# A change to a kernel

A Trainium2 kernel in Tile for eight cores. Each change is traced through the code before it is run; then its result is given, and at the end why.

## The inputs

From the reference program:

~~~python
kernel_name = 'mk_adj_resnorm_d2_adj_64_948a06'
~~~

The reference program's inputs, by name, type and shape, before any split over the cores:

~~~text
x: bfloat16 [128, 128, 64]
adj: bfloat16 [128, 128, 128]
L0_gnn_W1: bfloat16 [128, 192]
L0_gnn_b1: bfloat16 [192]
L0_gnn_W2: bfloat16 [192, 64]
L0_gnn_b2: bfloat16 [64]
L1_gnn_W1: bfloat16 [64, 64]
L1_gnn_b1: bfloat16 [64]
L1_gnn_W2: bfloat16 [64, 64]
L1_gnn_b2: bfloat16 [64]
L1_gnn_W_ih: bfloat16 [192, 64]
L1_gnn_b_ih: bfloat16 [192]
L1_gnn_W_hh: bfloat16 [192, 64]
L1_gnn_b_hh: bfloat16 [192]
~~~

## The kernel

This version passes the check below. Lines that stand in the diff are not repeated here, as marked.

~~~python
import concourse.bass as bass
from concourse import mybir
from concourse.masks import make_identity
from contextlib import ExitStack
F32 = mybir.dt.float32
BF = mybir.dt.bfloat16
# ... lines 7 to 119 stand in the diff
        pwf = pw[:].rearrange("p t g -> p (t g)")
# ... lines 121 to 289 stand in the diff
            nc.tensor.matmul(ht[:, hh, :], hs[:, q, 128 * hh:128 * hh + 128], ident[:], start=True, stop=False)
            nc.tensor.matmul(ht[:, hh, :], hv[:, q, 128 * hh:128 * hh + 128], AVT[g][:, q, :], start=False, stop=True)
# ... lines 292 to 390 stand in the diff
~~~

## The check

Each version is built for the chip and then run in the instruction-level simulator with its race detector on. The run must end, and the outputs must be finite and agree with the reference within bounds. A version can fail by a data race, a semaphore race, a deadlock, NaN or inf, wrong values, a read of memory that it has not written, or a refusal by the build. The simulator fills memory that was never written with NaN and refuses most reads of bytes that still belong to an earlier tile. Tile gives a tile its slot at its first write; tiles of one tag take their slots in the order in which the code first writes them, while other ready work may be reordered; a deadlock over slots is found when the kernel is built.

## Change 1, to the kernel above

~~~diff
--- before.py
+++ after.py
@@ -7,113 +7,141 @@
 ALU = mybir.AluOpType
 ACTF = mybir.ActivationFunctionType
 NB = 16
-G = 4
-NG = NB // G
+SIZES = (2, 4, 4, 4, 2)
+STARTS = (0, 2, 6, 10, 14)
+NG = len(SIZES)
+GM = max(SIZES)
 H = 192
 S1N = 16
 S2N = 8
 V2 = 96
-CD = 3
 MAGIC = 12582912.0
+UO = (0, 2, 4, 1, 3, 5)
+MAXP = ((0, 0), (0, 1), (1, 0), (1, 1), (2, 0))
+ORDER = (("p", 0, 0), ("p", 2, 1), ("p", 0, 1), ("p", 3, 0), ("p", 1, 0), ("p", 3, 1), ("p", 1, 1), ("o", 0), ("p", 2, 0), ("o", 1), ("o", 2))
 def input_shard_spec():
     s = ("core_a", "core_b", "hbm")
     return {"x": (s, None, None), "adj": (s, None, None)}
 def kernel(tc, ins, outs):
     nc = tc.nc
     x, adj, out = ins["x"], ins["adj"], outs[0]
+    SUB, MUL, ADD, MAX = ALU.subtract, ALU.mult, ALU.add, ALU.max
     es0 = ExitStack()
     es = ExitStack()
     fin = es0.enter_context(tc.tile_pool(name="fin", bufs=1))
     pool = lambda name, bufs, **kw: es.enter_context(tc.tile_pool(name=name, bufs=bufs, **kw))
     cst = pool("cst", 1)
     dram = pool("dram", 1, space=bass.MemoryType.DRAM)
-    psD = pool("psD", 2, space=bass.MemoryType.PSUM)
-    psH = pool("psH", 2, space=bass.MemoryType.PSUM)
-    psM = pool("psM", 2, space=bass.MemoryType.PSUM)
+    psD = pool("psD", 4, space=bass.MemoryType.PSUM)
+    psH = pool("psH", 1, space=bass.MemoryType.PSUM)
+    psM = pool("psM", 3, space=bass.MemoryType.PSUM)
     pq = pool("pq", 8)
-    pxp = pool("pxp", 3)
-    rp_ = pool("rp", 12)
+    pxp = pool("pxp", 4)
+    rp_ = pool("rp", 28)
     oh = pool("oh", 2)
     grp = pool("grp", 2)
+    sm = pool("sm", 3)
     adjn = cst.tile([128, NB, 128], BF, name="adjn")
-    xn = cst.tile([128, NB, 64], BF, name="xn")
-    nc.sync.dma_start(out=adjn[:, 0:G, :], in_=adj[0:G].rearrange("b j k -> j b k"))
-    nc.scalar.dma_start(out=xn[:, 0:G, :], in_=x[0:G].rearrange("b n f -> n b f"))
-    w1pq = cst.tile([65, 2, H], BF, name="w1pq")
-    wtmp = cst.tile([64, 2, H], BF, name="wtmp")
-    nc.scalar.dma_start(out=wtmp[:], in_=ins["L0_gnn_W1"].rearrange("(t f) h -> f t h", t=2))
-    nc.vector.memset(w1pq[64:65, 1, :], 0.0)
-    nc.scalar.dma_start(out=w1pq[64:65, 0, :], in_=ins["L0_gnn_b1"][None, :])
-    nc.sync.dma_start(out=adjn[:, G:, :], in_=adj[G:].rearrange("b j k -> j b k"))
-    nc.scalar.dma_start(out=xn[:, G:, :], in_=x[G:].rearrange("b n f -> n b f"))
-    w2 = cst.tile([128, 2, 64], BF, name="w2")
-    nc.vector.memset(w2[:], 0.0)
-    nc.sync.dma_start(out=w2[:, 0, :], in_=ins["L0_gnn_W2"][0:128, :])
-    nc.sync.dma_start(out=w2[0:64, 1, :], in_=ins["L0_gnn_W2"][128:192, :])
-    b2bc = cst.tile([128, 64], BF, name="b2bc")
-    nc.sync.dma_start(out=b2bc[:], in_=ins["L0_gnn_b2"][None, :].broadcast_to([128, 64]))
-    g1 = cst.tile([65, 64], BF, name="g1")
-    nc.sync.dma_start(out=g1[0:64], in_=ins["L1_gnn_W1"][:, :])
-    nc.sync.dma_start(out=g1[64:65], in_=ins["L1_gnn_b1"][None, :])
-    g2 = cst.tile([65, 64], BF, name="g2")
-    nc.sync.dma_start(out=g2[0:64], in_=ins["L1_gnn_W2"][:, :])
-    nc.sync.dma_start(out=g2[64:65], in_=ins["L1_gnn_b2"][None, :])
+    xn = cst.tile([128, NB, 65], BF, name="xn")
+    wt = cst.tile([65, 2, H], BF, name="wt")
+    g0 = SIZES[0]
+    nc.sync.dma_start(out=adjn[:, 0:g0, :], in_=adj[0:g0].rearrange("b j k -> j b k"))
+    nc.scalar.dma_start(out=xn[:, 0:g0, 0:64], in_=x[0:g0].rearrange("b n f -> n b f"))
+    nc.scalar.dma_start(out=wt[0:64], in_=ins["L0_gnn_W1"].rearrange("(t f) h -> f t h", t=2))
+    nc.vector.memset(wt[64:65, 1, :], 0.0)
+    nc.sync.dma_start(out=wt[64:65, 0, :], in_=ins["L0_gnn_b1"][None, :])
+    warm = cst.tile([128, 1], F32, name="warm")
+    nc.vector.memset(warm[:], 0.0)
+    nc.scalar.activation(out=warm[:], in_=warm[:], func=ACTF.Sigmoid)
+    nc.vector.memset(xn[:, :, 64:65], 1.0)
+    for a, e in ((2, 6), (6, NB)):
+        nc.sync.dma_start(out=adjn[:, a:e, :], in_=adj[a:e].rearrange("b j k -> j b k"))
+        nc.sync.dma_start(out=xn[:, a:e, 0:64], in_=x[a:e].rearrange("b n f -> n b f"))
     ident = cst.tile([128, 128], BF, name="ident")
     make_identity(nc, ident[:])
     uinc = cst.tile([128, 128], BF, name="uinc")
     nc.gpsimd.memset(uinc[:], 1.0)
     nc.gpsimd.affine_select(out=uinc[:], in_=uinc[:], pattern=[[1, 128]], compare_op=ALU.is_ge, fill=0.0, base=0, channel_multiplier=-1)
-    ustr = cst.tile([128, 128], BF, name="ustr")
-    nc.vector.tensor_tensor(out=ustr[:], in0=uinc[:], in1=ident[:], op=ALU.subtract)
     iov = cst.tile([128, V2], F32, name="iov")
     nc.gpsimd.iota(iov[:], pattern=[[1, V2]], base=0, channel_multiplier=0, allow_small_or_imprecise_dtypes=True)
-    cof = cst.tile([128, V2], F32, name="cof")
-    nc.vector.tensor_scalar(out=cof[:], in0=iov[:], scalar1=float(S2N), scalar2=float(S1N), op0=ALU.mult, op1=ALU.add)
-    b1s = cst.tile([128, 4, 32], BF, name="b1s")
-    nc.vector.memset(b1s[:], 0.0)
+    ustr = cst.tile([128, 128], BF, name="ustr")
+    nc.vector.tensor_tensor(out=ustr[:], in0=uinc[:], in1=ident[:], op=SUB)
+    ones = cst.tile([128, 1], BF, name="ones")
+    nc.vector.memset(ones[:], 1.0)
+    w1 = cst.tile([65, 2, H], BF, name="w1")
+    nc.vector.scalar_tensor_tensor(out=w1[:, 0, :], in0=wt[:, 0, :], scalar=-1.0, in1=wt[:, 1, :], op0=MUL, op1=SUB)
+    nc.vector.tensor_scalar(out=w1[:, 1, :], in0=wt[:, 1, :], scalar1=-1.0, scalar2=None, op0=MUL)
+    nident = cst.tile([128, 128], BF, name="nident")
+    nc.gpsimd.tensor_scalar(out=nident[:], in0=ident[:], scalar1=-1.0, scalar2=0.0, op0=MUL, op1=ADD)
+    e1 = cst.tile([128, 16, 16, 8], BF, name="e1")
+    for kind, *o in ORDER:
+        if kind == "p":
+            for p in (2 * o[1], 2 * o[1] + 1):
+                t = 4 * p + o[0]
+                nc.gpsimd.tensor_copy(out=e1[:, t], in_=nident[:, 8 * t:8 * t + 8][:, None, :].broadcast_to([128, 16, 8]))
+    e2 = cst.tile([V2, 6, 8, 16], BF, name="e2")
+    for u in UO:
+        nc.gpsimd.tensor_copy(out=e2[:, u], in_=nident[0:V2, 16 * u:16 * u + 16][:, None, :].broadcast_to([V2, 8, 16]))
+    w2 = cst.tile([128, 2, 64], BF, name="w2")
+    b2bc = cst.tile([128, 64], BF, name="b2bc")
+    g1 = cst.tile([65, 65], BF, name="g1")
+    g2 = cst.tile([65, 64], BF, name="g2")
+    wg = cst.tile([128, 256], BF, name="wg")
+    bg = cst.tile([2, 256], BF, name="bg")
+    ones2 = cst.tile([2, 128], BF, name="ones2")
+    cofr = cst.tile([1, GM, V2], BF, name="cofr")
+    b1n = cst.tile([128, 4, 32], BF, name="b1n")
+    b1p = cst.tile([128, 4, 32], BF, name="b1p")
     b2s = cst.tile([128, 2, 32], BF, name="b2s")
-    nc.vector.memset(b2s[:], 0.0)
-    fold = ident[:].rearrange("p (s v) -> p s v", v=8)
-    f8 = cst.tile([128, 8], F32, name="f8")
-    nc.vector.reduce_sum(out=f8[:], in_=ident[:].rearrange("p (s v) -> p v s", v=8), axis=mybir.AxisListType.X)
-    f16 = cst.tile([128, 16], F32, name="f16")
-    nc.vector.reduce_sum(out=f16[:], in_=ident[:].rearrange("p (s v) -> p v s", v=16), axis=mybir.AxisListType.X)
-    for c in range(4):
-        nc.vector.tensor_copy(out=b1s[:, c, 8 * c:8 * c + 8], in_=f8[:])
-    for c in range(2):
-        nc.vector.tensor_copy(out=b2s[:, c, 16 * c:16 * c + 16], in_=f16[:])
-    e1 = cst.tile([128, 16, 16, 8], BF, name="e1")
-    for t in range(16):
-        if t % 4 >= CD:
-            nc.gpsimd.tensor_copy(out=e1[:, t], in_=ident[:, 8 * t:8 * t + 8][:, None, :].broadcast_to([128, 16, 8]))
-    e2 = cst.tile([V2, 6, 8, 16], BF, name="e2")
-    for u in range(6):
-        nc.gpsimd.tensor_copy(out=e2[:, u], in_=ident[0:V2, 16 * u:16 * u + 16][:, None, :].broadcast_to([V2, 8, 16]))
-    half = cst.tile([128, G], F32, name="half")
-    nc.gpsimd.memset(half[:], -0.5)
-    ones = cst.tile([1, 128], BF, name="ones")
-    nc.vector.memset(ones[:], 1.0)
     mds, hsb, hvb = [], [], []
-    for i in range(2):
-        m = cst.tile([128, G, 128], BF, name=f"md{i}")
-        nc.gpsimd.memset(m[:], 0.0)
-        mds.append(m)
-        m = cst.tile([128, G, 256], BF, name=f"hsb{i}")
-        nc.gpsimd.memset(m[:], 0.0)
-        hsb.append(m)
-        m = cst.tile([V2, G, 256], BF, name=f"hvb{i}")
-        nc.gpsimd.memset(m[:], 0.0)
-        hvb.append(m)
-    nc.vector.tensor_tensor(out=w1pq[0:64, 0, :], in0=wtmp[:, 0, :], in1=wtmp[:, 1, :], op=ALU.add)
-    nc.vector.tensor_scalar(out=w1pq[0:64, 0, :], in0=w1pq[0:64, 0, :], scalar1=-1.0, scalar2=None, op0=ALU.mult)
-    nc.vector.tensor_scalar(out=w1pq[0:64, 1, :], in0=wtmp[:, 1, :], scalar1=-1.0, scalar2=None, op0=ALU.mult)
-    wg = cst.tile([128, 256], BF, name="wg")
-    bg = cst.tile([1, 2, 256], BF, name="bg")
-    def gru_weights():
+    ones1 = cst.tile([1, 128], BF, name="ones1")
+    nc.vector.memset(ones1[:], 1.0)
+    nc.vector.tensor_scalar(out=cofr[:], in0=iov[0:1][:, None, :].broadcast_to([1, GM, V2]), scalar1=-float(S2N), scalar2=-float(S1N), op0=MUL, op1=ADD)
+    def late_constants():
+        f8 = cst.tile([128, 8], F32, name="f8")
+        nc.vector.reduce_sum(out=f8[:], in_=ident[:].rearrange("p (s v) -> p v s", v=8), axis=mybir.AxisListType.X)
+        f16 = cst.tile([128, 16], F32, name="f16")
+        nc.vector.reduce_sum(out=f16[:], in_=ident[:].rearrange("p (s v) -> p v s", v=16), axis=mybir.AxisListType.X)
+        nc.vector.memset(b1p[:], 0.0)
+        nc.vector.memset(b2s[:], 0.0)
+        for c in range(4):
+            nc.vector.tensor_copy(out=b1p[:, c, 8 * c:8 * c + 8], in_=f8[:])
+        nc.vector.tensor_scalar(out=b1n[:], in0=b1p[:], scalar1=-1.0, scalar2=None, op0=MUL)
+        for c in range(2):
+            nc.vector.tensor_copy(out=b2s[:, c, 16 * c:16 * c + 16], in_=f16[:])
+        yield
+        for i in range(2):
+            m = cst.tile([128, GM, 128], BF, name=f"md{i}")
+            nc.gpsimd.memset(m[:], 0.0)
+            mds.append(m)
+            m = cst.tile([128, GM, 256], BF, name=f"hsb{i}")
+            nc.gpsimd.memset(m[:, :, H:], 0.0)
+            hsb.append(m)
+            m = cst.tile([V2, GM, 256], BF, name=f"hvb{i}")
+            nc.gpsimd.memset(m[:, :, H:], 0.0)
+            hvb.append(m)
+        yield
+        nc.vector.memset(w2[:], 0.0)
+        nc.sync.dma_start(out=w2[:, 0, :], in_=ins["L0_gnn_W2"][0:128, :])
+        nc.sync.dma_start(out=w2[0:64, 1, :], in_=ins["L0_gnn_W2"][128:192, :])
+        nc.sync.dma_start(out=b2bc[:], in_=ins["L0_gnn_b2"][None, :].broadcast_to([128, 64]))
+        nc.vector.memset(g1[:], 0.0)
+        nc.vector.memset(g1[64:65, 64:65], 1.0)
+        nc.sync.dma_start(out=g1[0:64, 0:64], in_=ins["L1_gnn_W1"][:, :])
+        nc.sync.dma_start(out=g1[64:65, 0:64], in_=ins["L1_gnn_b1"][None, :])
+        nc.sync.dma_start(out=g2[0:64], in_=ins["L1_gnn_W2"][:, :])
+        nc.sync.dma_start(out=g2[64:65], in_=ins["L1_gnn_b2"][None, :])
+        yield
+        nc.vector.memset(ones2[:], 1.0)
+        nc.vector.memset(bg[:], 0.0)
+        nc.sync.dma_start(out=bg[0:1, 0:192], in_=ins["L1_gnn_b_ih"][None, :])
+        nc.sync.dma_start(out=bg[1:2, 0:128], in_=ins["L1_gnn_b_hh"][None, 0:128])
+        nc.sync.dma_start(out=bg[1:2, 192:256], in_=ins["L1_gnn_b_hh"][None, 128:192])
         nc.vector.memset(wg[:], 0.0)
         wstk = cst.tile([96, 2, 128], BF, name="wstk")
         nc.sync.dma_start(out=wstk[:, :, 0:64], in_=ins["L1_gnn_W_ih"].rearrange("(t p) h -> p t h", t=2))
         nc.sync.dma_start(out=wstk[:, :, 64:128], in_=ins["L1_gnn_W_hh"].rearrange("(t p) h -> p t h", t=2))
+        yield
         pw = psM.tile([128, 2, 96], BF, name="pw", tag="m")
         for t in range(2):
             nc.tensor.transpose(pw[:, t, :], wstk[:, t, :], ident[0:96, 0:96])
@@ -121,169 +149,171 @@
         nc.vector.tensor_copy(out=wg[:, 0:128], in_=pwf[:, 0:128])
         nc.vector.tensor_copy(out=wg[0:64, 128:192], in_=pwf[0:64, 128:192])
         nc.vector.tensor_copy(out=wg[64:128, 192:256], in_=pwf[64:128, 128:192])
-        nc.vector.memset(bg[:], 0.0)
-        nc.sync.dma_start(out=bg[:, 0, 0:192], in_=ins["L1_gnn_b_ih"][None, :])
-        nc.sync.dma_start(out=bg[:, 1, 0:128], in_=ins["L1_gnn_b_hh"][None, 0:128])
-        nc.sync.dma_start(out=bg[:, 1, 192:256], in_=ins["L1_gnn_b_hh"][None, 128:192])
-    nx = cst.tile([65, NB, 128], BF, name="nx")
-    nc.vector.memset(nx[64:65], 1.0)
+        yield
     scr = [dram.tile([8, 4, 4, H], BF, name=f"scr{b}") for b in range(NB)]
     outacc = fin.tile([128, NB, 64], BF, name="outacc")
-    P, RPx, NQ, POV, PX = {}, {}, {}, {}, {}
+    every = fin.tile([128, 8, NB, 64], BF, name="every")
+    S, RPx, POV, PX, HT, R = {}, {}, {}, {}, {}, {}
     AT, MT, S1, S2, AM, AVT, NINV, MD = {}, {}, {}, {}, {}, {}, {}, {}
     def prep_p(g):
-        pt = psM.tile([64, G, 128], BF, name="pt", tag="m")
-        for q in range(G):
-            nc.tensor.transpose(pt[:, q, :], xn[:, g * G + q, :], ident[:])
-        nc.scalar.mul(nx[0:64, g * G:(g + 1) * G, :], pt[:], -1.0)
-        for q in range(G):
-            b = g * G + q
+        G, b0 = SIZES[g], STARTS[g]
+        pt = psM.tile([65, GM, 128], BF, name="pt", tag="m")
+        for q in range(G):
+            nc.tensor.transpose(pt[:, q, :], xn[:, b0 + q, :], ident[:])
+        xt = grp.tile([65, GM, 128], BF, name="xtr")
+        nc.scalar.copy(xt[:, 0:G], pt[:, 0:G])
+        yield
+        for q in range(G):
+            b = b0 + q
             pp = psM.tile([128, 2, H], F32, name="pp", tag="m")
-            nc.tensor.matmul(pp[:].rearrange("p t h -> p (t h)"), nx[:, b, :], w1pq[:].rearrange("p t h -> p (t h)"), start=True, stop=True)
+            nc.tensor.matmul(pp[:].rearrange("p t h -> p (t h)"), xt[:, q, :], w1[:].rearrange("p t h -> p (t h)"), start=True, stop=True)
             s = pq.tile([128, 2, H], BF, name="s")
             nc.scalar.copy(s[:], pp[:])
-            P[b] = s
-            for gg in range(4):
-                nc.sync.dma_start(out=scr[b][:].rearrange("v c g h -> g c v h")[gg], in_=s[32 * gg:32 * gg + 32, 0, :])
-            px = pxp.tile([128, CD, 4, H], BF, name="px")
-            nc.sync.dma_start(out=px[:], in_=scr[b][:, 0:CD].rearrange("v c g h -> v (c g h)")[None].broadcast_to([16, 8, CD * 4 * H]))
-            PX[b] = px
-            nq = pq.tile([128, H], BF, name="nq")
-            nc.gpsimd.tensor_scalar(out=nq[:], in0=s[:, 1, :], scalar1=-1.0, scalar2=0.0, op0=ALU.mult, op1=ALU.add)
-            NQ[b] = nq
+            S[b] = s
+            if g > 0:
+                for gg in range(4):
+                    nc.sync.dma_start(out=scr[b][:].rearrange("v c g h -> g c v h")[gg], in_=s[32 * gg:32 * gg + 32, 0, :])
+                px = pxp.tile([128, 10, H], BF, name="px")
+                nc.sync.dma_start(out=px[:], in_=scr[b][:].rearrange("v c g h -> v (c g) h")[:, 0:10].rearrange("v t h -> v (t h)")[None].broadcast_to([16, 8, 10 * H]))
+                PX[b] = px
             rp = pq.tile([128, H], BF, name="rp")
-            nc.vector.tensor_scalar(out=rp[:], in0=s[:, 0, :], scalar1=0.0, scalar2=None, op0=ALU.max)
+            nc.vector.tensor_scalar(out=rp[:], in0=s[:, 0, :], scalar1=-1.0, scalar2=0.0, op0=MUL, op1=MAX)
             RPx[b] = rp
+            yield
     def prep_a(g):
-        an = adjn[:, g * G:(g + 1) * G, :]
-        pa = psM.tile([128, G, 128], BF, name="pa", tag="m")
-        for q in range(G):
-            nc.tensor.transpose(pa[:, q, :], an[:, q, :], ident[:])
-        at = grp.tile([128, G, 128], BF, name="at")
-        nc.scalar.copy(at[:], pa[:])
-        mt = grp.tile([128, G, 128], BF, name="mt")
-        nc.vector.tensor_scalar(out=mt[:], in0=at[:], scalar1=0.0, scalar2=None, op0=ALU.is_gt)
-        mn = grp.tile([128, G, 128], BF, name="mn")
-        nc.vector.tensor_scalar(out=mn[:], in0=an, scalar1=0.0, scalar2=None, op0=ALU.is_gt)
-        pr = psM.tile([128, G, 128], F32, name="pr", tag="m")
-        nc.tensor.matmul(pr[:].rearrange("p a k -> p (a k)"), uinc[:], mt[:].rearrange("p a k -> p (a k)"), start=True, stop=True)
-        r1 = grp.tile([128, G, 128], BF, name="r1")
-        nc.vector.tensor_tensor(out=r1[:], in0=pr[:], in1=mt[:], op=ALU.mult)
-        pn = psM.tile([128, G, 128], F32, name="pn", tag="m")
-        for q in range(G):
-            nc.tensor.matmul(pn[:, q, :], mt[:, q, :], uinc[:], start=True, stop=True)
-        r1n = grp.tile([128, G, 128], BF, name="r1n")
-        nc.vector.tensor_tensor(out=r1n[:], in0=pn[:], in1=mn[:], op=ALU.mult)
-        deg = grp.tile([128, G], F32, name="deg")
-        nc.vector.tensor_copy(out=deg[:], in_=pn[:, :, 127])
-        c1 = grp.tile([128, G], F32, name="c1")
-        nc.vector.tensor_scalar(out=c1[:], in0=deg[:], scalar1=float(S1N), scalar2=1.0 / S2N, op0=ALU.max, op1=ALU.mult)
-        nc.vector.tensor_scalar(out=c1[:], in0=c1[:], scalar1=-(S1N / S2N) + 0.4375, scalar2=MAGIC, op0=ALU.add, op1=ALU.add)
-        cnt = grp.tile([128, G], F32, name="cnt")
-        nc.vector.tensor_scalar(out=cnt[:], in0=c1[:], scalar1=MAGIC, scalar2=None, op0=ALU.subtract)
-        cb = grp.tile([128, G], BF, name="cb")
-        nc.vector.tensor_copy(out=cb[:], in_=cnt[:])
-        ni = grp.tile([128, G], F32, name="ni")
-        nc.vector.tensor_scalar(out=ni[:], in0=cnt[:], scalar1=-float(S2N), scalar2=-float(S1N), op0=ALU.mult, op1=ALU.add)
-        nc.vector.tensor_tensor(out=ni[:], in0=ni[:], in1=deg[:], op=ALU.add)
+        G, b0 = SIZES[g], STARTS[g]
+        pa = psM.tile([128, GM, 128], BF, name="pa", tag="m")
+        for q in range(G):
+            nc.tensor.transpose(pa[:, q, :], adjn[:, b0 + q, :], ident[:])
+        at = grp.tile([128, GM, 128], BF, name="at")
+        mt = grp.tile([128, GM, 128], BF, name="mt")
+        nc.scalar.copy(at[:, 0:G], pa[:, 0:G])
+        if g == 0:
+            nc.vector.tensor_scalar(out=mt[:, 0:G], in0=pa[:, 0:G], scalar1=0.0, scalar2=None, op0=ALU.is_gt)
+        else:
+            nc.vector.tensor_scalar(out=mt[:, 0:G], in0=at[:, 0:G], scalar1=0.0, scalar2=None, op0=ALU.is_gt)
+        yield
+        pr = psM.tile([128, GM, 128], F32, name="pr", tag="m")
+        nc.tensor.matmul(pr[:, 0:G].rearrange("p a k -> p (a k)"), uinc[:], mt[:, 0:G].rearrange("p a k -> p (a k)"), start=True, stop=True)
+        dg = psM.tile([128, 3, GM], F32, name="dg", tag="m")
+        for q in range(G):
+            nc.tensor.matmul(dg[:, 0, q:q + 1], mt[:, q, :], ones[:], start=True, stop=True)
+        d16 = sm.tile([128, GM], F32, name="d16")
+        nc.vector.tensor_scalar(out=d16[:, 0:G], in0=dg[:, 0, 0:G], scalar1=float(S1N), scalar2=None, op0=SUB)
+        c1 = sm.tile([128, GM], F32, name="c1")
+        nc.vector.tensor_scalar(out=c1[:, 0:G], in0=d16[:, 0:G], scalar1=0.0, scalar2=(S2N - 1) / 2.0, op0=MAX, op1=ADD)
+        nc.vector.tensor_scalar(out=c1[:, 0:G], in0=c1[:, 0:G], scalar1=1.0 / S2N, scalar2=MAGIC, op0=MUL, op1=ADD)
+        cb = sm.tile([128, GM], BF, name="cb")
+        nc.vector.tensor_scalar(out=cb[:, 0:G], in0=c1[:, 0:G], scalar1=MAGIC, scalar2=None, op0=SUB)
+        nc.tensor.matmul(dg[:, 1, 0:G], ustr[:], cb[:, 0:G], start=True, stop=True)
+        nc.tensor.matmul(dg[:, 2, 0:G], uinc[:], cb[:, 0:G], start=True, stop=True)
+        r1 = grp.tile([128, GM, 128], BF, name="r1")
+        nc.vector.tensor_tensor(out=r1[:, 0:G], in0=pr[:, 0:G], in1=mt[:, 0:G], op=MUL)
+        ni = sm.tile([128, GM], F32, name="ni")
+        nc.gpsimd.tensor_scalar(out=ni[:, 0:G], in0=cb[:, 0:G], scalar1=-float(S2N), scalar2=0.0, op0=MUL, op1=ADD)
+        nc.gpsimd.tensor_tensor(out=ni[:, 0:G], in0=ni[:, 0:G], in1=d16[:, 0:G], op=ADD)
         NINV[g] = ni
-        stp = psM.tile([128, G], F32, name="stp", tag="m")
-        nc.tensor.matmul(stp[:], ustr[:], cb[:], start=True, stop=True)
-        st = grp.tile([128, G], F32, name="st")
-        nc.vector.tensor_copy(out=st[:], in_=stp[:])
-        en = grp.tile([128, G], F32, name="en")
-        nc.vector.tensor_tensor(out=en[:], in0=st[:], in1=cnt[:], op=ALU.add)
-        st8 = grp.tile([128, G], BF, name="st8")
-        nc.vector.tensor_scalar(out=st8[:], in0=st[:], scalar1=float(S2N), scalar2=None, op0=ALU.mult)
-        a0 = grp.tile([128, G, V2], BF, name="a0")
-        a1 = grp.tile([128, G, V2], BF, name="a1")
+        yield
+        st8 = sm.tile([128, GM], BF, name="st8")
+        nc.vector.tensor_scalar(out=st8[:, 0:G], in0=dg[:, 1, 0:G], scalar1=float(S2N), scalar2=None, op0=MUL)
+        a0 = grp.tile([128, GM, V2], BF, name="a0")
+        a1 = grp.tile([128, GM, V2], BF, name="a1")
         ib = iov[:, None, :].broadcast_to([128, G, V2])
-        nc.vector.tensor_tensor(out=a0[:], in0=ib, in1=st[:, :, None].broadcast_to([128, G, V2]), op=ALU.is_ge)
-        nc.vector.tensor_tensor(out=a1[:], in0=ib, in1=en[:, :, None].broadcast_to([128, G, V2]), op=ALU.is_ge)
-        am = grp.tile([128, G, V2], BF, name="am")
-        nc.vector.tensor_tensor(out=am[:], in0=a0[:], in1=a1[:], op=ALU.subtract)
-        pat = psM.tile([V2, G, 128], BF, name="pat", tag="m")
+        nc.vector.tensor_tensor(out=a0[:, 0:G], in0=ib, in1=dg[:, 1, 0:G, None].broadcast_to([128, G, V2]), op=ALU.is_ge)
+        nc.vector.tensor_tensor(out=a1[:, 0:G], in0=ib, in1=dg[:, 2, 0:G, None].broadcast_to([128, G, V2]), op=ALU.is_ge)
+        am = grp.tile([128, GM, V2], BF, name="am")
+        nc.vector.tensor_tensor(out=am[:, 0:G], in0=a0[:, 0:G], in1=a1[:, 0:G], op=SUB)
+        pn = psM.tile([128, GM, 128], BF, name="pn", tag="m")
+        for q in range(G):
+            nc.tensor.transpose(pn[:, q, :], r1[:, q, :], ident[:])
+        r1n = grp.tile([128, GM, 128], BF, name="r1n")
+        nc.scalar.copy(r1n[:, 0:G], pn[:, 0:G])
+        yield
+        s1 = oh.tile([128, GM * 16, S1N, 8], BF, name="s1")
+        r1v = r1[:, 0:G].rearrange("p q (t v) -> p (q t) v", v=8)
+        for s in range(S1N):
+            nc.vector.tensor_scalar(out=s1[:, 0:G * 16, s, :], in0=r1v, scalar1=float(s + 1), scalar2=None, op0=ALU.is_equal)
+            if s % 4 == 3:
+                yield
+        r2p = psM.tile([128, GM, V2], F32, name="r2p", tag="m")
+        nc.tensor.matmul(r2p[:, 0:G].rearrange("p q v -> p (q v)"), ones1[:], cofr[:, 0:G].rearrange("p q v -> p (q v)"), start=True, stop=False, skip_group_check=True)
+        for q in range(G):
+            nc.tensor.matmul(r2p[:, q, :], r1n[:, q, :], am[:, q, :], start=False, stop=False, skip_group_check=True)
+            nc.tensor.matmul(r2p[:, q, :], st8[:, q:q + 1].broadcast_to([128, 128]), am[:, q, :], start=False, stop=True, skip_group_check=True)
+        r2 = grp.tile([128, GM, V2], BF, name="r2")
+        nc.scalar.copy(r2[:, 0:G], r2p[:, 0:G])
+        s2 = oh.tile([128, GM * 6, S2N, 16], BF, name="s2")
+        r2v = r2[:, 0:G].rearrange("p q (t v) -> p (q t) v", v=16)
+        for s in range(S2N):
+            (nc.vector if g == 0 else nc.gpsimd).tensor_scalar(out=s2[:, 0:G * 6, s, :], in0=r2v, scalar1=float(s + 1), scalar2=None, op0=ALU.is_equal)
+        yield
+        pat = psM.tile([V2, GM, 128], BF, name="pat", tag="m")
         for q in range(G):
             nc.tensor.transpose(pat[:, q, :], am[:, q, :], ident[:])
-        avt = grp.tile([V2, G, 128], BF, name="avt")
-        nc.scalar.copy(avt[:], pat[:])
-        r2p = psM.tile([128, G, V2], F32, name="r2p", tag="m")
-        for q in range(G):
-            nc.tensor.matmul(r2p[:, q, :], r1n[:, q, :], am[:, q, :], start=True, stop=False)
-            nc.tensor.matmul(r2p[:, q, :], st8[:, q:q + 1].broadcast_to([128, 128]), am[:, q, :], start=False, stop=True)
-        r2 = grp.tile([128, G, V2], BF, name="r2")
-        nc.vector.tensor_tensor(out=r2[:], in0=r2p[:], in1=cof[:, None, :].broadcast_to([128, G, V2]), op=ALU.subtract)
-        s1 = oh.tile([128, G * 16, S1N, 8], BF, name="s1")
-        s2 = oh.tile([128, G * 6, S2N, 16], BF, name="s2")
-        r1v = r1[:].rearrange("p q (t v) -> p (q t) v", v=8)
-        r2v = r2[:].rearrange("p q (t v) -> p (q t) v", v=16)
-        for s in range(S1N):
-            nc.vector.tensor_scalar(out=s1[:, :, s, :], in0=r1v, scalar1=float(s + 1), scalar2=None, op0=ALU.is_equal)
-        for s in range(S2N):
-            nc.gpsimd.tensor_scalar(out=s2[:, :, s, :], in0=r2v, scalar1=float(s + 1), scalar2=None, op0=ALU.is_equal)
-        md = mds[g % 2]
-        v = lambda t: t[:].rearrange("p q (g i) -> p (q g) i", g=4)[:, :, 0:8 * CD]
-        nc.vector.scalar_tensor_tensor(out=v(md), in0=v(r1), scalar=float(S1N), in1=v(mt), op0=ALU.is_le, op1=ALU.mult)
-        MD[g] = md
+        avt = grp.tile([V2, GM, 128], BF, name="avt")
+        nc.scalar.copy(avt[:, 0:G], pat[:, 0:G])
         AT[g], MT[g], S1[g], S2[g], AM[g], AVT[g] = at, mt, s1, s2, am, avt
+        yield
+        if g > 0:
+            md = mds[g % 2]
+            vs = [lambda t: t[:, 0:G].rearrange("p q (g i) -> p (q g) i", g=4)[:, :, 0:16]]
+            vs += [lambda t, o=o: t[:, 0:G, o:o + 8] for o in (16, 48)]
+            for v in vs:
+                nc.vector.scalar_tensor_tensor(out=v(md), in0=v(r1), scalar=float(S1N), in1=v(mt), op0=ALU.is_le, op1=MUL)
+            MD[g] = md
+        yield
     def prep_v(g):
-        for q in range(G):
-            b = g * G + q
+        for q in range(SIZES[g]):
+            b = STARTS[g] + q
             po = psM.tile([V2, H], F32, name="po", tag="m")
-            nc.tensor.matmul(po[:], AM[g][:, q, :], P[b][:, 0, :], start=True, stop=True)
+            nc.tensor.matmul(po[:], AM[g][:, q, :], S[b][:, 0, :], start=True, stop=True)
             pv = pq.tile([V2, H], BF, name="pv")
             nc.scalar.copy(pv[:], po[:])
             POV[b] = pv
-    R = {}
-    UO = [0, 2, 4, 1, 3, 5]
-    def gather(b):
-        g, q = divmod(b, G)
-        pos = lambda d, p: d[:, 512 * (p // 2) + H * (p % 2):512 * (p // 2) + H * (p % 2) + H]
-        two = lambda d: d[:].rearrange("p (a c) -> p a c", a=2)[:, :, 0:2 * H]
-        R[b] = []
-        for c in range(4):
-            d = psD.tile([128, 1024], F32, name="d")
-            for p in range(4):
-                t = 4 * p + c
-                lt = S1[g][:, 16 * q + t].rearrange("p s v -> p (s v)")
-                if c < CD:
-                    nc.tensor.matmul(pos(d, p), lt, P[b][:, 1, :], start=True, stop=True)
+            yield
+    def gather(b, g, q):
+        R[b] = {}
+        k = 0
+        for kind, *o in ORDER:
+            d = psD.tile([128, 512], F32, name="d")
+            use_max = g > 0 and kind == "p" and tuple(o) in MAXP
+            for i in range(2):
+                dd = d[:, H * i:H * i + H]
+                if kind == "p":
+                    t = 4 * (2 * o[1] + i) + o[0]
+                    lt = S1[g][:, 16 * q + t].rearrange("p s v -> p (s v)")
+                    if not use_max:
+                        nc.tensor.matmul(dd, e1[:, t].rearrange("p s v -> p (s v)"), S[b][:, 0, :], start=True, stop=False)
+                    nc.tensor.matmul(dd, lt, S[b][:, 1, :], start=use_max, stop=True)
                 else:
-                    nc.tensor.matmul(pos(d, p), e1[:, t].rearrange("p s v -> p (s v)"), P[b][:, 0, :], start=True, stop=False)
-                    nc.tensor.matmul(pos(d, p), lt, NQ[b][:], start=False, stop=True)
-            r = rp_.tile([128, 4, H], BF, name="r")
-            rr = r[:].rearrange("p (a c) h -> p a (c h)", a=2)
-            if c < CD:
-                nc.vector.tensor_tensor(out=rr, in0=two(d), in1=PX[b][:, c].rearrange("p (a c) h -> p a (c h)", a=2), op=ALU.max)
+                    u = UO[2 * o[0] + i]
+                    nc.tensor.matmul(dd, e2[:, u].rearrange("p s v -> p (s v)"), POV[b][:], start=True, stop=False)
+                    nc.tensor.matmul(dd, S2[g][:, 6 * q + u].rearrange("p s v -> p (s v)"), S[b][:, 1, :], start=False, stop=True)
+            r = rp_.tile([128, 2, H], BF, name="r")
+            rf = r[:].rearrange("p a h -> p (a h)")
+            if use_max:
+                n = 4 * o[0] + 2 * o[1]
+                nc.vector.tensor_tensor(out=rf, in0=d[:, 0:2 * H], in1=PX[b][:, n:n + 2].rearrange("p a h -> p (a h)"), op=ALU.min)
+            elif kind == "p" and tuple(o) in MAXP:
+                nc.vector.tensor_scalar(out=rf, in0=d[:, 0:2 * H], scalar1=0.0, scalar2=None, op0=MAX)
             else:
-                nc.scalar.activation(out=rr, in_=two(d), func=ACTF.Relu)
-            R[b].append(r)
-        for lo, n in ((0, 4), (4, 2)):
-            d = psD.tile([128, 1024], F32, name="d")
-            for p in range(n):
-                u = UO[lo + p]
-                nc.tensor.matmul(pos(d, p), e2[:, u].rearrange("p s v -> p (s v)"), POV[b][:], start=True, stop=False)
-                nc.tensor.matmul(pos(d, p), S2[g][:, 6 * q + u].rearrange("p s v -> p (s v)"), NQ[b][:], start=False, stop=True)
-            r = rp_.tile([128, 4, H], BF, name="r")
-            if n == 4:
-                nc.scalar.activation(out=r[:].rearrange("p (a c) h -> p a (c h)", a=2), in_=two(d), func=ACTF.Relu)
-            else:
-                nc.scalar.activation(out=r[:, 0:2].rearrange("p c h -> p (c h)"), in_=d[:, 0:2 * H], func=ACTF.Relu)
-            R[b].append(r)
-    HT = {}
-    def reduce(b):
-        g, q = divmod(b, G)
+                nc.scalar.activation(out=rf, in_=d[:, 0:2 * H], func=ACTF.Relu)
+            R[b][(kind, *o)] = r
+            yield
+    def reduce(b, g, q):
         hm = psH.tile([128, 2, H], F32, name="hm")
         for c in range(4):
             for p in range(4):
-                nc.tensor.matmul(hm[32 * p:32 * p + 32, 0, :], b1s[:, c, :], R[b][c][:, p, :], start=(c == 0), stop=False, skip_group_check=True)
-        for p in range(4):
-            nc.tensor.matmul(hm[32 * p:32 * p + 32, 0, :], MD[g][:, q, 32 * p:32 * p + 32], NQ[b][:], start=False, stop=True, skip_group_check=True)
+                w = b1n if g > 0 and (c, p // 2) in MAXP else b1p
+                nc.tensor.matmul(hm[32 * p:32 * p + 32, 0, :], w[:, c, :], R[b][("p", c, p // 2)][:, p % 2, :], start=(c == 0), stop=(c == 3 and g == 0), skip_group_check=True)
+        if g > 0:
+            for p in range(4):
+                nc.tensor.matmul(hm[32 * p:32 * p + 32, 0, :], MD[g][:, q, 32 * p:32 * p + 32], S[b][:, 1, :], start=False, stop=True, skip_group_check=True)
         for k, u in enumerate(UO):
             p, c = divmod(u, 2)
-            nc.tensor.matmul(hm[32 * p:32 * p + 32, 1, :], b2s[:, c, :], R[b][4 + k // 4][:, k % 4, :], start=(c == 0), stop=(c == 1), skip_group_check=True)
+            nc.tensor.matmul(hm[32 * p:32 * p + 32, 1, :], b2s[:, c, :], R[b][("o", k // 2)][:, k % 2, :], start=(c == 0), stop=(c == 1), skip_group_check=True)
         hs, hv = hsb[g % 2], hvb[g % 2]
-        nc.vector.scalar_tensor_tensor(out=hs[:, q, 0:H], in0=RPx[b][:], scalar=NINV[g][:, q:q + 1], in1=hm[:, 0, :], op0=ALU.mult, op1=ALU.add)
+        nc.vector.scalar_tensor_tensor(out=hs[:, q, 0:H], in0=RPx[b][:], scalar=NINV[g][:, q:q + 1], in1=hm[:, 0, :], op0=MUL, op1=ADD)
         nc.scalar.copy(hv[:, q, 0:H], hm[0:V2, 1, :])
         ht = psM.tile([128, 2, 128], F32, name="ht", tag="m")
         for hh in range(2):
@@ -292,99 +322,142 @@
         h = pq.tile([128, 2, 128], BF, name="h")
         nc.scalar.copy(h[:], ht[:])
         HT[b] = h
-    def layernorm(o, xi):
-        mvt = grp.tile([128, G, 2], F32, name="mvt")
-        for q in range(G):
-            st = grp.tile([128, 6], F32, name="bst")
+    def layernorm(o, xi, G):
+        mvt = sm.tile([128, GM, 2], F32, name="mvt")
+        for q in range(G):
+            st = sm.tile([128, 6], F32, name="bst")
             nc.vector.bn_stats(out=st[:], in_=xi[:, q, :])
             nc.vector.bn_aggr(out=mvt[:, q, :], in_=st[:])
-        ve = grp.tile([128, G], F32, name="ve")
-        nc.vector.tensor_scalar(out=ve[:], in0=mvt[:, :, 1], scalar1=1e-5, scalar2=None, op0=ALU.add)
-        rs = grp.tile([128, G], F32, name="rs")
-        nc.gpsimd.tensor_tensor(out=rs[:], in0=ve[:], in1=half[:], op=ALU.pow)
-        for q in range(G):
-            nc.vector.tensor_scalar(out=o[:, q, :], in0=xi[:, q, :], scalar1=mvt[:, q, 0:1], scalar2=rs[:, q:q + 1], op0=ALU.subtract, op1=ALU.mult)
+        rs = sm.tile([128, GM], F32, name="rs")
+        nc.vector.tensor_scalar(out=rs[:, 0:G], in0=mvt[:, 0:G, 1], scalar1=1e-5, scalar2=-0.5, op0=ADD, op1=ALU.pow)
+        yield
+        xc = grp.tile([128, GM, 64], F32, name="xc")
+        nc.vector.tensor_tensor(out=xc[:, 0:G], in0=xi[:, 0:G], in1=mvt[:, 0:G, 0:1].broadcast_to([128, G, 64]), op=SUB)
+        nc.vector.tensor_tensor(out=o, in0=xc[:, 0:G], in1=rs[:, 0:G, None].broadcast_to([128, G, 64]), op=MUL)
+        yield
+    x1s = []
+    for i in range(2):
+        t = cst.tile([128, GM, 65], BF, name=f"x1_{i}")
+        nc.vector.memset(t[:, :, 64:65], 1.0)
+        x1s.append(t)
     def l1(g):
-        zp = psM.tile([128, G, 64], F32, name="zp", tag="m")
-        for q in range(G):
-            b = g * G + q
+        G, b0 = SIZES[g], STARTS[g]
+        zp = psM.tile([128, GM, 64], F32, name="zp", tag="m")
+        for q in range(G):
+            b = b0 + q
             nc.tensor.matmul(zp[:, q, :], HT[b][:, 0, :], w2[:, 0, :], start=True, stop=False)
             nc.tensor.matmul(zp[:, q, :], HT[b][:, 1, :], w2[:, 1, :], start=False, stop=False)
             nc.tensor.matmul(zp[:, q, :], MT[g][:, q, :], b2bc[:], start=False, stop=True)
-        xr = grp.tile([128, G, 64], F32, name="xr")
-        nc.vector.tensor_tensor(out=xr[:], in0=zp[:], in1=xn[:, g * G:(g + 1) * G, :], op=ALU.add)
-        x1 = grp.tile([128, G, 64], F32, name="x1")
-        layernorm(x1, xr)
-        x1b = grp.tile([128, G, 64], BF, name="x1b")
-        nc.gpsimd.tensor_copy(out=x1b[:], in_=x1[:])
-        xt = psM.tile([64, G, 128], BF, name="xt", tag="m")
-        for q in range(G):
-            nc.tensor.transpose(xt[:, q, :], x1b[:, q, :], ident[:])
-        stk = grp.tile([128, G, 128], BF, name="stk")
-        nc.scalar.copy(stk[64:128], xt[:])
-        x1t = grp.tile([65, G, 128], BF, name="x1t")
-        nc.vector.tensor_copy(out=x1t[0:64], in_=xt[:])
-        nc.gpsimd.memset(x1t[64:65], 1.0)
-        m1p = psM.tile([64, G * 128], F32, name="m1p", tag="m")
-        nc.tensor.matmul(m1p[:], g1[:], x1t[:].rearrange("p a n -> p (a n)"), start=True, stop=True)
-        m1 = grp.tile([65, G, 128], BF, name="m1")
-        nc.gpsimd.memset(m1[64:65], 1.0)
-        nc.scalar.activation(out=m1[0:64].rearrange("p a n -> p (a n)"), in_=m1p[:], func=ACTF.Relu)
-        m2p = psM.tile([128, G, 64], F32, name="m2p", tag="m")
+        xr = grp.tile([128, GM, 64], F32, name="xr")
+        nc.vector.tensor_tensor(out=xr[:, 0:G], in0=zp[:, 0:G], in1=xn[:, b0:b0 + G, 0:64], op=ADD)
+        yield
+        x1 = x1s[g % 2]
+        yield from layernorm(x1[:, 0:G, 0:64], xr, G)
+        xt = psM.tile([65, GM, 128], BF, name="xt", tag="m")
+        for q in range(G):
+            nc.tensor.transpose(xt[:, q, :], x1[:, q, :], ident[:])
+        x1t = grp.tile([65, GM, 128], BF, name="x1t")
+        nc.scalar.copy(x1t[:, 0:G], xt[:, 0:G])
+        stk = grp.tile([128, GM, 128], BF, name="stk")
+        nc.vector.tensor_copy(out=stk[64:128, 0:G], in_=xt[0:64, 0:G])
+        yield
+        m1p = psM.tile([65, GM * 128], F32, name="m1p", tag="m")
+        nc.tensor.matmul(m1p[:, 0:G * 128], g1[:], x1t[:, 0:G].rearrange("p a n -> p (a n)"), start=True, stop=True)
+        m1 = grp.tile([65, GM, 128], BF, name="m1")
+        nc.scalar.activation(out=m1[:, 0:G].rearrange("p a n -> p (a n)"), in_=m1p[:, 0:G * 128], func=ACTF.Relu)
+        yield
+        m2p = psM.tile([128, GM, 64], F32, name="m2p", tag="m")
         for q in range(G):
             nc.tensor.matmul(m2p[:, q, :], m1[:, q, :], g2[:], start=True, stop=True)
-        m2 = grp.tile([128, G, 64], BF, name="m2")
-        nc.scalar.activation(out=m2[:], in_=m2p[:], func=ACTF.Relu)
-        msp = psM.tile([64, G, 128], F32, name="msp", tag="m")
+        m2 = grp.tile([128, GM, 64], BF, name="m2")
+        nc.scalar.activation(out=m2[:, 0:G], in_=m2p[:, 0:G], func=ACTF.Relu)
+        yield
+        msp = psM.tile([64, GM, 128], F32, name="msp", tag="m")
         for q in range(G):
             nc.tensor.matmul(msp[:, q, :], m2[:, q, :], AT[g][:, q, :], start=True, stop=True)
-        nc.scalar.activation(out=stk[0:64], in_=msp[:], func=ACTF.Relu)
-        rz = grp.tile([128, G, 128], F32, name="rz")
-        nn = grp.tile([128, G, 64], F32, name="nn")
-        for hh in range(2):
+        nc.scalar.activation(out=stk[0:64, 0:G], in_=msp[:, 0:G], func=ACTF.Relu)
+        yield
+        rz = grp.tile([128, GM, 128], F32, name="rz")
+        nn = grp.tile([128, GM, 64], F32, name="nn")
+        for hh in range(G // 2):
             gp = psM.tile([128, 2, 256], F32, name="gp", tag="m")
+            nc.tensor.matmul(gp[:], ones2[:], bg[:][:, None, :].broadcast_to([2, 2, 256]), start=True, stop=False, skip_group_check=True)
             for u in range(2):
-                nc.tensor.matmul(gp[:, u, :], ones[:], bg[:, 0, :], start=True, stop=False)
-                nc.tensor.matmul(gp[:, u, :], ones[:], bg[:, 1, :], start=False, stop=False)
-                nc.tensor.matmul(gp[:, u, :], stk[:, 2 * hh + u, :], wg[:], start=False, stop=True)
+                nc.tensor.matmul(gp[:, u, :], stk[:, 2 * hh + u, :], wg[:], start=False, stop=True, skip_group_check=True)
             sl = slice(2 * hh, 2 * hh + 2)
             nc.scalar.activation(out=rz[:, sl, :], in_=gp[:, :, 0:128], func=ACTF.Sigmoid)
             t1 = grp.tile([128, 2, 64], F32, name="t1")
-            nc.vector.tensor_tensor(out=t1[:], in0=gp[:, :, 192:256], in1=rz[:, sl, 0:64], op=ALU.mult)
-            nc.vector.tensor_tensor(out=t1[:], in0=gp[:, :, 128:192], in1=t1[:], op=ALU.add)
+            nc.vector.tensor_tensor(out=t1[:], in0=gp[:, :, 192:256], in1=rz[:, sl, 0:64], op=MUL)
+            nc.vector.tensor_tensor(out=t1[:], in0=gp[:, :, 128:192], in1=t1[:], op=ADD)
             nc.scalar.activation(out=nn[:, sl, :], in_=t1[:], func=ACTF.Tanh)
-        t2 = grp.tile([128, G, 64], F32, name="t2")
-        nc.vector.tensor_tensor(out=t2[:], in0=x1[:], in1=nn[:], op=ALU.subtract)
-        nc.vector.tensor_tensor(out=t2[:], in0=t2[:], in1=rz[:, :, 64:128], op=ALU.mult)
-        nc.vector.tensor_tensor(out=nn[:], in0=nn[:], in1=x1[:], op=ALU.add)
-        nc.vector.tensor_tensor(out=t2[:], in0=t2[:], in1=nn[:], op=ALU.add)
-        layernorm(outacc[:, g * G:(g + 1) * G, :], t2)
-    prep_a(0)
-    prep_p(0)
-    prep_v(0)
-    for b in range(NB):
-        g, q = divmod(b, G)
-        gather(b)
-        if b > 0:
-            reduce(b - 1)
-        if q == 0 and g > 0:
-            l1(g - 1)
-        if q == 0 and g == 0:
-            gru_weights()
+            yield
+        last = g == NG - 1
+        t2 = grp.tile([128, GM, 64], F32, name="t2")
+        t3 = grp.tile([128, GM, 64], F32, name="t3")
+        xb = x1[:, 0:G, 0:64]
+        nc.vector.tensor_tensor(out=t2[:, 0:G], in0=xb, in1=nn[:, 0:G], op=SUB)
+        (nc.vector if last else nc.gpsimd).tensor_tensor(out=t3[:, 0:G], in0=xb, in1=nn[:, 0:G], op=ADD)
+        nc.vector.tensor_tensor(out=t2[:, 0:G], in0=t2[:, 0:G], in1=rz[:, 0:G, 64:128], op=MUL)
+        nc.vector.tensor_tensor(out=t2[:, 0:G], in0=t2[:, 0:G], in1=t3[:, 0:G], op=ADD)
+        yield
+        yield from layernorm(outacc[:, b0:b0 + G, :], t2, G)
+    def drain(gen, n=10 ** 9):
+        for _ in range(n):
+            if next(gen, 1) is not None:
+                return False
+        return True
+    def chain(*gens):
+        for gen in gens:
+            yield from gen
+    def wrap(gen):
+        for _ in gen:
+            yield
+    def zipg(a, b):
+        a, b = iter(a), iter(b)
+        while True:
+            x0 = next(a, 1)
+            x1_ = next(b, 1)
+            if x0 is not None and x1_ is not None:
+                return
+            yield
+    drain(zipg(prep_a(0), prep_p(0)))
+    drain(prep_v(0))
+    lc = late_constants()
+    prev = None
+    fill = []
+    for g in range(NG):
+        G = SIZES[g]
+        fill = []
+        if g == 0:
+            drain(lc, 2)
+            fill.append([lc, 3, 0.0])
+        if g > 0:
+            fill.append([l1(g - 1), 16, 0.12])
         if g + 1 < NG:
-            if q == 1:
-                prep_a(g + 1)
-            if q == 2:
-                prep_p(g + 1)
-                prep_v(g + 1)
-    reduce(NB - 1)
-    l1(NG - 1)
+            fill.append([chain(zipg(prep_a(g + 1), prep_p(g + 1)), prep_v(g + 1)), 10 + SIZES[g + 1], 0.0])
+        slots = 11 * G
+        done = [0] * len(fill)
+        slot = 0
+        for q in range(G):
+            b = STARTS[g] + q
+            for j, _ in enumerate(gather(b, g, q)):
+                if j == 3 and prev is not None:
+                    reduce(*prev)
+                for i, (gen, n, off) in enumerate(fill):
+                    want = int(n * max(0.0, (slot + 1) / slots - off) / (0.8 - off))
+                    while done[i] < want:
+                        drain(gen, 1)
+                        done[i] += 1
+                slot += 1
+            prev = (b, g, q)
+        for gen, n, off in fill:
+            drain(gen)
+    reduce(*prev)
+    drain(l1(NG - 1))
     es.close()
-    with tc.tile_pool(name="fin2", bufs=1) as fin2:
-        every = fin2.tile([128, 8, NB, 64], BF, name="every")
-        with tc.collective(replica_groups=[list(range(8))], shared_outs=[every[:]], sems=1) as cc:
-            (recv,) = cc.sems
-            cc.remote_dma_broadcast_einops(every[:].rearrange("p r b f -> p r (b f)"), outacc[:].rearrange("p b f -> p (b f)"), remote_sem=recv, repeat="R p f -> S p R f")
-            cc.wait_inc(recv, 16, acquire=[every[:]])
-        nc.sync.dma_start(out=out.rearrange("(r b) p f -> p r b f", r=8), in_=every[:])
+    with tc.collective(replica_groups=[list(range(8))], shared_outs=[every[:]], sems=1) as cc:
+        (recv,) = cc.sems
+        cc.remote_dma_broadcast_einops(every[:].rearrange("p r b f -> p r (b f)"), outacc[:].rearrange("p b f -> p (b f)"), remote_sem=recv, repeat="R p f -> S p R f")
+        cc.wait_inc(recv, 16, acquire=[every[:]])
+    nc.sync.dma_start(out=out.rearrange("(r b) p f -> p r b f", r=8), in_=every[:])
     es0.close()
~~~

### Trace

1. The diff, hunk by hunk.
   - Constants: equal groups of four become SIZES (2,4,4,4,2), with STARTS, ORDER and MAXP.
   - Pools: psD 4, psH 1, psM 3, pxp 4, rp 28, a new `sm` with 3; `grp` stays `pool("grp", 2)`.
   - Constant tiles: xn gets a ones column, w1 changes sign, e1 and e2 are built from `nident`, and b1n, b1p, ones2, cofr and the generator `late_constants` appear.
   - prep_p, prep_a, prep_v, gather, layernorm and l1 become generators or take G; prep_a computes degrees through `dg`, and x1 becomes BF with 65 columns.
   - gather uses one-bank `d` tiles and min against PX; reduce selects b1n or b1p.
   - The driver interleaves l1(g-1), the preps of g+1 and gather(g) slot by slot.
   - `every` moves into the outer pool `fin`.

2. PSUM banks. `d` is [128,512] F32, 2048 bytes, one bank, times 4. `hm` is 2·192·4 = 1536 bytes, one bank. The largest "m" tiles, pr, m1p, msp and gp, are 2048 bytes, one bank each, times 3. The total is 4+1+3 = 8, exactly the eight banks that the Trainium skill's PSUM page gives.

3. Do the signs agree? `w1[:, 0, :]` is -(W0+W1) with bias -b1, and xn column 64 is 1, so S[:,0] = -P; S[:,1] = -Q. The e1 path gives (-I)(-P) - Q = P - Q, then Relu. The min path gives min(-Q,-P) = -max(P,Q), and b1n negates it; MD times S[:,1] adds -Q. Both give relu(P-Q). For e2, POV holds -P and e2 holds -I. The signs close.

4. MAXP, PX and md. (c, half) with n = 4c + 2·half covers rows 0..9, and px holds `[:, 0:10]`. The md columns are 0..15 of every 32-block, plus 16..23 and 48..55, which are c=2 for p=0,1. They agree.

5. Accumulation flags. In r2p, one start=True matmul sets all columns, then start=False adds. In gp, the bias matmul spans 2·256 columns and then each u adds. In dg, each start clears only bits, and the finished columns keep their data. No partial sum is lost.

6. First writers. `mds`, `hsb` and `hvb` are appended in the second step of late_constants, and `drain(lc, 2)` runs before the first gather. b1p, b1n and b2s come in the first step, before reduce(0). w2, g1, g2, wg and bg are finished by the closing `drain(gen)` of group 0, before l1(0). These close.

7. Can px block? In group 1 the prep of px[6] comes at about slot 5 and needs PX[2], whose last read is at ORDER index 8 of gather(2). gather(2) needs nothing from px[6], so the DMA merely waits. The s tiles: S[9] needs S[1], released by reduce(1) at slot 3 of group 1, earlier in the code. These close too.

8. Now two `grp` tiles that live across groups: `at = grp.tile(...)` and `mt = grp.tile(...)`, two slots each. So at(2) and mt(2), written by prep_a(2) in group 1, need the slots of at(0) and mt(0). Who reads those last? `nc.tensor.matmul(zp[:, q, :], MT[g][:, q, :], b2bc[:], ...)` and `nc.tensor.matmul(msp[:, q, :], m2[:, q, :], AT[g][:, q, :], ...)`, both in l1(0), which is also a fill of group 1. In the earlier version l1(g-1) was called at q==0 and prep_a(g+1) at q==1, so the reads preceded the new writes.

9. The order in group 1: G=4, slots=44. fill[0] is [l1(0), 16, 0.12]; fill[1] is the prep, with n = 10 + 4 = 14 and off 0.
   - Prep: want = int(14·(slot+1)/44/0.8). At slot 1 it is int(0.80) = 0; at slot 2, int(1.19) = 1. At slot 4 it is int(1.99) = 1; at slot 5, int(2.39) = 2.
   - l1: want = int(16·((slot+1)/44 - 0.12)/0.68). At slot 5 it is int(0.38) = 0; at slot 6, int(0.92) = 0; at slot 7, int(1.45) = 1.
   - msp is the seventh step of l1 (xr; two layernorm steps; xt; m1p; m2p; msp). want = 7 needs slot+1 ≥ 18.4, that is slot 18.
   So the code order is: slot 2 pa, at(2), mt(2), pt; slot 5 pr(2), dg(2), pp; slot 7 zp of l1(0); slot 18 msp.

10. Could the scheduler simply run l1(0) earlier? All of pa, pt, pr, dg, pp, zp and msp carry tag "m" in psM, and tiles of one tag are first written in code order. Thus zp and msp cannot take their first write before pr(2). The first write of pr is `nc.tensor.matmul(pr[...], uinc[:], mt[...])`, which needs mt(2). mt(2) needs the slot of mt(0), released only after zp of l1(0). It also reads `at[:, 0:G]` for g>0, and at(2) needs the slot of at(0), released only after msp.
    The cycle is pr(2) → mt(2) → slot of mt(0) → zp(l1(0)) → order of tag m → pr(2), and a second one runs through at and msp. A free psM bank does not help, since the order of first writes blocks zp, not the bank count. The gathers do not break it, because they release only psD, rp and PX.

11. Is at(0) or mt(0) perhaps free by other means? MT[0] and AT[0] hold those very tiles, and l1(0) is created only in group 1, so no earlier read ends their life. Group 0 itself raises no such conflict, as the second slot of each tag was fresh.

12. Remaining places, briefly. stk, x1t and m1 turn over one per group inside l1, with no reader in a later group. s1 and s2 of g-1 are fully read before group g. The residual x1 is now BF, a small rounding at most. SBUF holds about 33 KB for s1, 22 KB for rp, 16 KB each for pq and `every`, and less elsewhere, far below 208 KiB.

13. Weighing: values, signs, banks and first writes hold. The one fault is the slot cycle in group 1 between prep_a(2) and l1(0), fixed by the code order and independent of timing. The forecast is that the build finds a deadlock over slots before any value is compared.

Verdict before the run: it deadlocks (chance of passing: 5 in 100).

### Result

The version deadlocked.

~~~text
concourse.bass_interp.DeadlockException: Deadlock detected!
Tile at_749 (needed by I-751, InstTensorCopy from kernel.py::190) is waiting for a slot of tag 'at' (without tag= or offset=, a tile's tag is its name) of pool 'grp' (bufs=2); all of that tag's slots are held by at_227, at_371.
If the tiles on a line above must be live at the same time, raise bufs= for their tag or give some of them another tag.
Core 0, ins I-752, InstTensorScalarPtr from kernel.py::194 deadlocked waiting for instruction I-751, InstTensorCopy from kernel.py::190 to complete in instruction I-752
Core 0, ins I-812, InstMatmult from kernel.py::197 deadlocked waiting for instruction I-752, InstTensorScalarPtr from kernel.py::194 to complete in instruction I-812
Core 0, ins I-814, InstMatmult from kernel.py::200 deadlocked waiting for instruction I-752, InstTensorScalarPtr from kernel.py::194 to complete in instruction I-814
Core 0, ins I-814, InstMatmult from kernel.py::200 deadlocked waiting for instruction I-812, InstMatmult from kernel.py::197 to start in instruction I-814
Core 0, ins I-815, InstMatmult from kernel.py::200 deadlocked waiting for instruction I-752, InstTensorScalarPtr from kernel.py::194 to complete in instruction I-815
Core 0, ins I-815, InstMatmult from kernel.py::200 deadlocked waiting for instruction I-814, InstMatmult from kernel.py::200 to start in instruction I-815
Core 0, ins I-815, InstMatmult from kernel.py::200 deadlocked waiting for instruction I-812, InstMatmult from kernel.py::197 to start in instruction I-815
Core 0, ins I-816, InstMatmult from kernel.py::200 deadlocked waiting for instruction I-814, InstMatmult from kernel.py::200 to start in instruction I-816
Core 0, ins I-816, InstMatmult from kernel.py::200 deadlocked waiting for instruction I-815, Inst
~~~

## Trying a fix

Steps 8 to 10 found this fault: at_749, written by I-751, is at(2), and at_227 and at_371 are at(0) and at(1). mt follows the same pattern. Each tag needs a third slot, so a three-slot pool holds just these two.

~~~diff
--- before.py
+++ after.py
@@ -41,4 +41,5 @@
     oh = pool("oh", 2)
     grp = pool("grp", 2)
+    keep = pool("keep", 3)
     sm = pool("sm", 3)
     adjn = cst.tile([128, NB, 128], BF, name="adjn")
@@ -186,6 +187,6 @@
         for q in range(G):
             nc.tensor.transpose(pa[:, q, :], adjn[:, b0 + q, :], ident[:])
-        at = grp.tile([128, GM, 128], BF, name="at")
-        mt = grp.tile([128, GM, 128], BF, name="mt")
+        at = keep.tile([128, GM, 128], BF, name="at")
+        mt = keep.tile([128, GM, 128], BF, name="mt")
         nc.scalar.copy(at[:, 0:G], pa[:, 0:G])
         if g == 0:
~~~

With three slots, at(2) and mt(2) start fresh, and at(3) and mt(3) in group 2 need only slots that l1(0) released in group 1. The third slots add 2 KiB per partition. avt, s, h and px have their last reads clear of this cycle. The remaining risk is a second fault, in values or in the reordered constants, that the build-time deadlock hid; the signs and accumulation flags recount cleanly, so a pass is likelier than not. Chance of passing: 77 in 100.

The patched version stopped with an error in the simulator.

~~~text
concourse.bass_interp.WorkerFailure: Worker process crashed during simulation: 1 (exit code 1), 2 (exit code 1), 3 (exit code 1), 4 (exit code 1), 5 (exit code 1), 6 (exit code 1), 7 (exit code 1), 8 (exit code 1)
Worker 1 raised NotImplementedError: DVE TensorScalarPtr wait:S[DVE_88]>=135 out=[dt.float32@rs_914_set:[[4, 128], [1, 2]]] in=[dt.float32@mvt_907_set+1:[[8, 128], [2, 2]], 0.00001, -0.5] op0=AluOpType.add reverse0=False op1=AluOpType.pow reverse1=False apply_transpose=False is_tensor_scalar_addr=False is_scalar_tensor_tensor=False is_tensor_tensor_scan=False negate_second_output=False  layer=timed_kernel: pow has no VectorE implementation on trn2 (neuron-cc rejects it); use GpSimd
(The other workers' errors are in this exception's `raised`, and on stderr.)
~~~

### A second try, on top of the first

The run shows that the slot cycle is gone: the build succeeds and the simulator now executes code that the deadlock hid. Worker 1 stops at a DVE TensorScalarPtr that reads mvt_907 and writes rs_914 with the immediates 0.00001 and -0.5, op0 add and op1 pow, because pow has no VectorE implementation on trn2. That is the rs line in layernorm, where change 1 fused the epsilon add with the power. The earlier version added on VectorE into ve and raised to the power on GpSimd, with a tile half of -0.5. A repair has to move pow off VectorE. Restoring that two-instruction form uses an operation that already passed the check; a fused GpSimd form would be untried. No other printed line uses pow.

~~~diff
--- before.py
+++ after.py
@@ -331,5 +331,7 @@
             nc.vector.bn_aggr(out=mvt[:, q, :], in_=st[:])
         rs = sm.tile([128, GM], F32, name="rs")
-        nc.vector.tensor_scalar(out=rs[:, 0:G], in0=mvt[:, 0:G, 1], scalar1=1e-5, scalar2=-0.5, op0=ADD, op1=ALU.pow)
+        ve = sm.tile([128, GM], F32, name="ve")
+        nc.vector.tensor_scalar(out=ve[:, 0:G], in0=mvt[:, 0:G, 1], scalar1=1e-5, scalar2=None, op0=ADD)
+        nc.gpsimd.tensor_tensor(out=rs[:, 0:G], in0=ve[:, 0:G], in1=half[:, 0:G], op=ALU.pow)
         yield
         xc = grp.tile([128, GM, 64], F32, name="xc")
@@ -337,4 +339,6 @@
         nc.vector.tensor_tensor(out=o, in0=xc[:, 0:G], in1=rs[:, 0:G, None].broadcast_to([128, G, 64]), op=MUL)
         yield
+    half = cst.tile([128, GM], F32, name="half")
+    nc.gpsimd.memset(half[:], -0.5)
     x1s = []
     for i in range(2):
~~~

The power runs on GpSimd from two SBUF tiles, as in the passing version, over the G columns just written. The tile ve turns over inside layernorm, so three slots in sm suffice, and both tiles need only a few bytes. The first layernorm belongs to l1(0), so much of the kernel, the later groups and the collective included, may not have run yet. A third hidden fault or a value out of bounds remains possible, but the recount found none. Chance of passing: 82 in 100.

The patched version passed the check.

The patched version passed, so three slots for `at` and `mt` and `pow` on GpSimd suffice together; it was not run on a chip. The patch cures both faults. The interleaving of `l1(g - 1)` with the preps of group g + 1 stays. Given up are 2 KiB per partition and the fused form of the `rs` line: two instructions now stand in its place, and VectorE's product into `o` waits for GpSimd's result. No other printed place needs mending.

## Why change 1 failed

The rule that decides the deadlock, that tiles of one tag are first written in code order, comes from the check's terms. Before the change, the calls of `l1(g - 1)` at q == 0 and `prep_a(g + 1)` at q == 1 put the last reads of a slot ahead of its next writer.

The second fault has its own rule, given by the simulator's message: on trn2 VectorE has no `pow`. The earlier `layernorm` kept to it by raising to the power on GpSimd.

On a chip. The build stops while the instructions are being ordered, so no program exists and nothing reaches a chip.

The trace in hindsight. The forecast of a deadlock was right, and steps 8 to 10 decided it. Step 9's counts hold on recount: the prep's first step at slot 2, its second at 5, l1's first at 7 and its seventh at 18.

Step 11 holds too: it speaks of the tags `at` and `mt`, and in group 0 `prep_a(1)` takes the second, fresh slot of each.

Step 13 calls the slot cycle "The one fault", which is false. The `rs` line of `layernorm` put `pow` on VectorE, and the deadlock hid that. The trace never asks on which engine the power runs.

Some side remarks are false, though the forecast does not rest on them. Step 1 says that w1 changes sign, but the old weights were already -(W0+W1) and -W1. Only the bias row turns negative, and x is no longer negated.

Step 7 says that S[1] is released by reduce(1), but reduce(1) runs with g == 0 and reads no S. The last reader of S[1] is gather(1), still earlier in the code, so the conclusion stands.

Step 10 says that the gathers release only psD, rp and PX. They are also the last readers of S1, S2 and POV, and the rp tiles are read last by reduce, but none of these is `at` or `mt`.

Step 12 says "less elsewhere", but the tags of `grp` come to 20,480 bytes per slot, about 41 KB over two slots, which is more than s1 holds. The margin to 208 KiB is therefore smaller than "far below" suggests.

The first message names only tag `at`, so the mt cycle of step 10 is not shown separately, though the patched version moves `mt` too. The stopped build settled nothing about values, signs or accumulation flags; the patched version, which leaves those lines as the change wrote them, then agreed with the reference within bounds.

To carry over. When serial calls become interleaved generators, list each tile whose last reader sits in the slower generator and compare its tag's slot count with the groups alive at once. Then check whether a shared PSUM tag keeps that reader behind the new writer. Where a change also moves an operation to another engine, check separately that the engine has it, since a deadlock in the build hides such a fault.
